# A change to a kernel

A Trainium2 kernel in raw Bass. Each change is traced through the code before it is run; then its result is given, and at the end why.

## The inputs

From the reference program:

~~~python
kernel_name = 'mk_lm_tower_d1_tok_ids768_r4_5d402c'
~~~

The reference program's inputs, by name, type and shape:

~~~text
x: int32 [2, 1024]
mask_BS_f1_0: float32 [2, 1024]
L0_tok_W3: float32 [64, 5, 3]
L0_tok_W5: float32 [64, 5, 5]
L0_tok_W7: float32 [64, 5, 7]
L0_tok_ln_gamma: float32 [192]
L0_tok_ln_beta: float32 [192]
L0_attn_qkv_w: float32 [2304, 192]
L0_attn_qkv_b: float32 [2304]
L0_attn_proj_w: float32 [192, 768]
L0_attn_proj_b: float32 [192]
L0_ffn_gumbel_weights: float32 [3]
L0_ffn_n1l_g: float32 [192]
L0_ffn_n1l_b: float32 [192]
L0_ffn_n1s_g: float32 [192]
L0_ffn_n1s_b: float32 [192]
L0_ffn_w_qkv: float32 [192, 576]
L0_ffn_w_proj: float32 [192, 192]
L0_ffn_b_proj: float32 [192]
L0_ffn_n2l_g: float32 [192]
L0_ffn_n2l_b: float32 [192]
L0_ffn_n2s_g: float32 [192]
L0_ffn_n2s_b: float32 [192]
L0_ffn_w_fc1: float32 [192, 768]
L0_ffn_b_fc1: float32 [768]
L0_ffn_w_fc2: float32 [768, 192]
L0_ffn_b_fc2: float32 [192]
~~~

## The kernel

This version passes the check below. Parts that the changes do not touch are left out, as marked.

~~~python
from contextlib import ExitStack
import concourse.bass as bass
from concourse import mybir
F32 = mybir.dt.float32
F32R = mybir.dt.float32r
BF16 = mybir.dt.bfloat16
I32 = mybir.dt.int32
ALU = mybir.AluOpType
ACT = mybir.ActivationFunctionType
AX = mybir.AxisListType
P = 128
B = 2
S = 1024
N = B * S
C = 192
CH = C - P
TB = N // P
KB = S // P
HALF = S // 2
H = 12
D1 = 64
D2 = 16
PAIRS = H // 2
MROW = 96
KC = MROW + 2
# ... lines 26 to 28 left out
F = 4 * C
FB = F // P
NROT = 3
NP = 4
def tower(nc, a, out):
    with ExitStack() as ctx:
        def sb(name, shape, dt=F32):
            return ctx.enter_context(nc.sbuf_tensor(name, shape, dt))
        def sem(name):
            return ctx.enter_context(nc.semaphore(name))
        PS = ctx.enter_context(nc.psum_tensor("PS", [P, 8, HALF], F32))
# ... lines 40 to 43 left out
        XAh = sb("XAh", [P, N], F32R)
        XAl = sb("XAl", [P, N], F32R)
        XC = sb("XC", [P, N], F32R)
        BIG = sb("BIG", [P, 12288])
        QK = sb("QK", [P, 8 * S], F32R)
        PA = sb("PA", [P, 6 * S])
        TQ = sb("TQ", [P, S])
        HH = sb("HH", [P, S], F32R)
        LL = sb("LL", [P, S], F32R)
        V1 = sb("V1", [P, B, KB, P])
        WRAW = sb("WRAW", [P, 2, 3, P])
        WH = sb("WH", [P, 2, 3, P], F32R)
        WL = sb("WL", [P, 2, 3, P], F32R)
        WP1 = sb("WP1", [P, 2, PAIRS, C])
        WP2 = sb("WP2", [MROW, B, 2, C])
        MZ = sb("MZ", [P, 2, KB, P], BF16)
# ... lines 60 to 66 left out
        STAT = sb("STAT", [P, TB, 6])
# ... lines 68 to 81 left out
        bias2 = sb("bias2", [P, B, C])
# ... lines 83 to 91 left out
        def q3_of(u):
            return QK[:, (u % 3) * S:(u % 3 + 1) * S]
        def k3_of(u):
            return QK[:, (3 + u % 3) * S:(4 + u % 3) * S]
        def prob(i):
            return PA[:, (i % NP) * S:(i % NP + 1) * S]
        def psum_of(u):
            return PA[:, (NP + u % 2) * S:(NP + 1 + u % 2) * S]
        OT = BIG[:, :].rearrange("p (b h x n) -> p b h x n", b=B, h=PAIRS, x=2)
        Y = BIG[:, 0:TB * C].rearrange("p (t c) -> p t c", t=TB)
        NT = BIG[:, TB * C:TB * C + TB * 2 * P].rearrange("p (t c) -> p t c", t=TB)
        V2W = D2 + 1
        V2 = BIG[:, 6144:6144 + B * KB * H * V2W].rearrange("p (b t h d) -> p b t h d", b=B, t=KB, h=H)
# ... lines 105 to 118 stand in the diff
        act_step = sem("act_step")
        pool_step = sem("pool_step")
        consts = sem("consts")
        conv_in = sem("conv_in")
# ... lines 123 to 132 left out
        wl_done = sem("wl_done")
        w_used = sem("w_used")
        b_ready = sem("b_ready")
        rowmax = sem("rowmax")
# ... lines 137 to 143 left out
        rec_done = sem("rec_done")
        ot_done = sem("ot_done")
# ... lines 146 to 149 left out
        proj_ready = sem("proj_ready")
        proj_used = sem("proj_used")
        w_loaded = sem("w_loaded")
# ... lines 153 to 166 stand in the diff
        fc2_used = sem("fc2_used")
        stored = sem("stored")
        nphase = {}
        def barrier(eng, name):
            nphase[name] = nphase.get(name, 0) + 1
            eng.drain().then_inc(phase_done, 1)
            eng.wait_ge(phase_done, 5 * nphase[name])
# ... lines 174 to 192 left out
        def key_of(tile):
            slot, kind, x, owner = tile
# ... lines 195 to 205 left out
                n = tile_no[var][key]
            return n + p * BODY if var == MID else n
        PV1 = NP + KB * 2 * H
# ... lines 209 to 214 stand in the diff
            for dst, src in [(PA[0:CONV_ROWS, 0:N].bitcast(I32), a["windows"]), (PA[0:CONV_ROWS, N:N + C], a["convw"]),
                             (vocab[:, :], a["vocab"]), (maskc[:, :], a["mask"]), (identF[:, :], a["ident"]),
                             (gcols[:, :, :, :, :].rearrange("p a b c d -> p (a b c d)"), a["gcols"]),
                             (qks[:, :], a["qks"]), (bvc[:, :], a["bvc"]), (b1c[:, :], a["b1c"]),
                             (WP1[:, :, :, :].rearrange("p a b c -> p (a b c)"), a["wp1"]),
                             (WP2[:, 0, :, :].rearrange("p b c -> p (b c)"), a["wp2"]),
                             (gw[:, :], a["gw"].partition_broadcast(P)),
                             (rows[:, :, :], a["rows"].partition_broadcast(P))]:
                sp.dma_start(dst, src).then_inc(loads, 16)
# ... lines 224 to 227 left out
            def move(k, nth):
                sp.wait_ge(ll_done, nth)
                mb, mc = moved_b[k % 2], moved_c[k % 2]
                for dst, src, sem_ in [(q_of(k)[0:D1], HH[0:D1], mb), (q_of(k)[D1:P], LL[0:D1], mb),
                                       (k_of(k)[0:D1], HH[D1:P], mb), (k_of(k)[D1:P], HH[D1:P], mb),
                                       (q2_of(k)[0:D1], HH[0:D1], mc), (k2_of(k)[0:D1], LL[D1:P], mc)]:
                    sp.dma_start(dst.bitcast(F32), src.bitcast(F32)).then_inc(sem_, 16)
            move(0, 1)
            move(1, 2)
            def body1(p, var):
                if var != LAST:
                    nth = sp.snap(p + 1) if var == MID else p + 1
                    sp.wait_ge(wl_done, nth)
# ... lines 241 to 250 left out
            body1(0, FIRST)
            with sp.Fori(1, PAIRS - 1) as p:
                body1(p, MID)
# ... lines 254 to 288 stand in the diff
                        keys_used = reg(R1 + it * 6 * ROT2 + PRO2 + ROT2 * (j + 1))
                        h = reg(3 * it + (j + 3) // 2)
                        sp.wait_ge(rot_ready, keys_used)
                        load3((j + 3) % 2, h, j)
            with sp.Fori(0, H // 3 - 1) as it:
                body2(it, False)
# ... lines 295 to 322 stand in the diff
            sp.wait_ge(stored, 16 * TB)
            barrier(sp, "sp")
        @block.gpsimd
        def _(pool):
            nc.gpsimd.memset(ones[:, :], 1.0).then_inc(consts, 1)
            nc.gpsimd.memset(MZ[:, :, :, :], 0.0).then_inc(consts, 1)
            pool.wait_ge(loads, 16 * 13)
            nc.gpsimd.tensor_scalar(WP2[:, 1, :, :], WP2[:, 0, :, :], gw[0:MROW, 0:1], None, ALU.mult).then_inc(pool_step, 1)
            nc.gpsimd.tensor_scalar(bias2[:, 1, :], rows[:, 3, :], gw[:, 0:1], None, ALU.mult).then_inc(pool_step, 1)
            nc.gpsimd.tensor_scalar(biasM[:, 1, :], rows[:, 4, :], gw[:, 0:1], None, ALU.mult).then_inc(pool_step, 1)
            nc.gpsimd.tensor_copy(bias2[:, 0, :], rows[:, 3, :]).then_inc(pool_step, 1)
# ... lines 334 to 336 left out
            pool.sem_inc(psum_step, NP)
            def body1(p, var):
                for j in range(4):
                    u = 4 * p + j
                    for i in range(1, KB):
                        pool.wait_ge(rot_done, number(var, p, (j, "C", 1, i)) + 1)
                        if i == 1:
                            pool.wait_ge(rec_done, 4 * u + 4)
                            nc.gpsimd.tensor_tensor(psum_of(j), prob(0), prob(1), ALU.add).then_inc(psum_step, 1)
                        else:
                            pool.wait_ge(psum_step, NP + 7 * u + i - 1)
                            nc.gpsimd.tensor_tensor(psum_of(j), prob(i), psum_of(j), ALU.add).then_inc(psum_step, 1)
            body1(0, FIRST)
            with pool.Fori(1, PAIRS - 1) as p:
# ... lines 351 to 360 stand in the diff
                stage_v(u % 2, u // 2, u)
            def body2(it, last):
                for j in range(6):
                    if not (last and j >= 3):
                        pool.wait_ge(pv_done, PV1 + KB * (6 * it + j + 1))
                        stage_v((j + 3) % 2, 3 * it + (j + 3) // 2, j)
# ... lines 367 to 380 stand in the diff
            act.wait_ge(loads, 16 * 13)
            for t in range(TB):
                act.wait_ge(conv_out, t // 2 * 2 + 2)
                nc.scalar.activation(HT[:, t, :], PS[:, t // 2, 256 * (t % 2):256 * (t % 2) + C], ACT.Identity,
                                     scale=maskc[:, t:t + 1]).then_inc(h0_ready, 1)
# ... lines 386 to 394 left out
            def transposed(stage):
                for g in range(4):
# ... lines 397 to 399 left out
                    for c, dst in ((0, XAh), (1, XC)):
                        nc.scalar.activation(dst[:, cols], PS[:, 2 * (g % 2) + c, :], ACT.Identity,
                                             scale=gcols[:, stage, g // 2, c, 0:1], bias=gcols[:, stage, g // 2, c, 1:2])\
# ... lines 403 to 405 left out
            act.sem_inc(o_copied, 1)
            def take(n):
                act.wait_ge(rot_ready, n + 1)
            def t_half(k, hh, hcol, n):
                take(n)
                nc.scalar.activation(TQ[:, HALF * hh:HALF * hh + HALF], rotT[k % NROT], ACT.Identity,
                                     scale=qks[:, 0:1], bias=qkbs[:, hcol:hcol + 1]).then_inc(rot_done, 1)
            def v_tile(k, b, part, n):
                take(n)
                blk = VBLK[part]
# ... lines 416 to 430 left out
            def body1(p, var):
                for j in range(4):
                    u = 4 * p + j
                    for tile in unit_tiles(j, var):
                        i, kind, x, owner = tile
# ... lines 436 to 446 left out
                        elif kind == "D":
                            take(n)
                            act.wait_ge(rec_done, 4 * (4 * p + owner) + 8)
# ... lines 450 to 458 left out
            def copy_o(u):
                act.wait_ge(pv_done, NP + KB * (u + 1))
                act.wait_ge(ot_done, 2 * u + 2)
                nc.scalar.activation(ORAW[:, :], psO, ACT.Copy).then_inc(o_copied, 1)
            body1(0, FIRST)
            with act.Fori(1, PAIRS - 1) as p:
                body1(p, MID)
            body1(PAIRS - 1, LAST)
            copy_o(4 * PAIRS - 1)
            barrier(act, "act")
            std()
            std()
# ... lines 471 to 491 stand in the diff
                nc.scalar.activation(q3_of(0)[MROW:MROW + 2, HALF * hh:HALF * hh + HALF], rotT[hh][MROW:MROW + 2, :],
                                     ACT.Copy).then_inc(rot_done, 1)
            def body2(it, last):
                for j in range(6):
                    u = 6 * it + j
                    k = ROT2 * j + PRO2
                    for i in range(KB):
                        if i == 7:
                            if not (last and j == 5):
                                for hh in range(2):
                                    act.wait_ge(rot_ready, base + it * 6 * ROT2 + k + 1)
                                    nc.scalar.activation(q3_of(j + 1)[MROW:MROW + 2, HALF * hh:HALF * hh + HALF],
                                                         rotT[k % NROT][MROW:MROW + 2, :], ACT.Copy).then_inc(rot_done, 1)
                                    k += 1
                        for hh in range(2):
                            act.wait_ge(rot_ready, base + it * 6 * ROT2 + k + 1)
                            if hh == 0:
                                act.wait_ge(pv_done, PV1 - NP + KB * u + i + 1)
                            nc.scalar.activation(prob(i)[:, HALF * hh:HALF * hh + HALF], rotT[k % NROT], ACT.Exp)\
                                .then_inc(rot_done, 1)
                            k += 1
# ... lines 513 to 519 stand in the diff
            barrier(act, "act")
            nh = 0
            for g in range(4):
                for e in range(1 if g < 2 else 3):
                    for m in range(FB):
# ... lines 525 to 532 left out
        def _(dve):
            cnt = [0]
            def link(ins):
                cnt[0] += 1
                ins.then_inc(dve_step, 1)
                dve.wait_ge(dve_step, cnt[0])
            def note(ins):
                cnt[0] += 1
                ins.then_inc(dve_step, 1)
            nln = [0]
            def stats(src, eps):
                for t in range(TB):
                    note(nc.vector.bn_stats(STAT[:, t, :], src[:, t, :]))
                dve.wait_ge(dve_step, cnt[0])
# ... lines 547 to 570 left out
            for i, heads, ch in ((1, HKEEP[1] * D2, KEEP[1]), (2, HKEEP[2] * D2, KEEP[2])):
# ... lines 572 to 577 left out
                dve.wait_ge(dve_step, cnt[0])
            dve.wait_ge(h0_ready, TB)
# ... lines 580 to 584 left out
            link(nc.vector.tensor_tensor(HT[:, :, :], HT[:, :, :], b3, ALU.add))
# ... lines 586 to 589 left out
            nx = [0]
            def transposed(stage):
                for g in range(4):
# ... lines 593 to 599 stand in the diff
                        dve.wait_ge(xt_high, 2 * (n - 1) + c + 1)
                        nc.vector.tensor_scalar(t[c], PS[:, 2 * (g % 2) + c, :], gcols[:, stage, g // 2, c, 0:1],
                                                gcols[:, stage, g // 2, c, 1:2], ALU.mult, ALU.add).then_inc(xt_t, 1)
                    dve.wait_ge(xt_t, 2 * n)
                    nc.vector.tensor_tensor(XAl[:, cols], t[0], XAh[:, cols].bitcast(F32), ALU.subtract).then_inc(xt_low, 1)
                    nc.vector.tensor_tensor(XC[64:P, cols], t[1][64:P], XC[64:P, cols].bitcast(F32), ALU.subtract)\
# ... lines 606 to 611 left out
            dve.wait_ge(dve_step, cnt[0])
            for i in range(2):
                nc.vector.memset(k2_of(i)[MROW:MROW + 2].bitcast(F32), 1.0).then_inc(consts, 1)
            barrier(dve, "dve")
            def split_w(p):
                dve.wait_ge(raw1, 32 * p + 32)
                nc.vector.tensor_scalar(qkbs[:, :], qkb[:, :], qks[:, 0:1], None, ALU.mult).then_inc(wh_done, 1)
                nc.vector.tensor_copy(WH[:, :, :, :], WRAW[:, :, :, :]).then_inc(wh_done, 1)
                dve.wait_ge(wh_done, 2 * p + 2)
                nc.vector.tensor_tensor(WL[:, :, :, :], WRAW[:, :, :, :], WH[:, :, :, :].bitcast(F32), ALU.subtract)\
                    .then_inc(wl_done, 1)
            def parts(u, n):
                dve.wait_ge(rot_done, n + 1)
                nc.vector.tensor_copy(HH[:, :], TQ[:, :]).then_inc(hh_done, 1)
                dve.wait_ge(hh_done, u + 1)
                nc.vector.tensor_tensor(LL[:, :], TQ[:, :], HH[:, :].bitcast(F32), ALU.subtract).then_inc(ll_done, 1)
# ... lines 628 to 657 left out
            def outputs(u, jj, pp):
                dve.wait_ge(o_copied, u + 2)
                dve.wait_ge(rec_done, 8 + 4 * (u + 1))
                for lo in range(2):
                    half = lo if jj % 2 == 0 else 1 - lo
                    s = slice(D1 * lo, D1 * lo + D1)
                    dst = OT[s, jj // 2, pp, half, :] if isinstance(pp, int) else \
# ... lines 665 to 702 left out
            dve.wait_ge(proj_ready, 1)
            link(nc.vector.tensor_tensor(bias1[:, :], PS[:, 7, 0:C], rows[:, 2, :], ALU.add))
            for t in range(TB):
                link(nc.vector.tensor_tensor(HT[:, t, :], HT[:, t, :], bias1[:, :], ALU.add))
                dve.wait_ge(proj_ready, t + 2)
                nc.vector.tensor_tensor(HT[:, t, :], PS[:, t % 7, 0:C], HT[:, t, :], ALU.add).then_inc(proj_used, 1)
            dve.wait_ge(proj_used, TB)
            stats(HT, 1e-5)
            normalise(Y, HT)
            stats(Y, 1e-5)
# ... lines 713 to 741 stand in the diff
                dve.sem_inc(o2_stored[i], 64)
            for n in range(AHEAD):
                row_max(n // KB, n % KB, KB * UB + n, UB + n // KB - 1)
                if n == KB - 1:
                    split_max(0, UB, KB * (UB + 1))
            def body2(it, last):
                for j in range(6):
                    u = 6 * it + j
                    for i in range(KB):
                        w = KB * j + i + AHEAD
                        if not (last and w >= 6 * KB):
                            row_max(w // KB, w % KB, it * 6 * KB + KB * UB + w, 6 * it + UB + w // KB - 1)
                            if w % KB == KB - 1:
# ... lines 755 to 761 stand in the diff
                nc.vector.tensor_copy(O2S[j % 2], psO[:, 0:256]).then_inc(o2_copied, 1)
# ... lines 763 to 779 stand in the diff
            twice()
            link(nc.vector.tensor_tensor(HT[:, :, :], HT[:, :, :], Y[:, :, :], ALU.add))
            for b in range(B):
                note(nc.vector.tensor_tensor(HT[:, KB * b:KB * b + KB, :], HT[:, KB * b:KB * b + KB, :],
                                             biasM[:, b, :].unsqueeze(1).broadcast_to([P, KB, C]), ALU.add))
            dve.wait_ge(dve_step, cnt[0])
# ... lines 786 to 802 stand in the diff
            barrier(dve, "dve")
        @block.tensor
        def _(pe):
            pe.wait_ge(conv_in, 1)
            pe.wait_ge(dve_step, 2)
            WS = WH[:, :, :, :].rearrange("p a b c -> p (a b c)")[0:CONV_ROWS, 0:C]
            for t in range(TB):
# ... lines 810 to 813 left out
            def transposed():
                n0 = nx[0]
                for g in range(4):
                    if g >= 2:
                        pe.wait_ge(xt_t, 2 * (n0 + g - 1))
                    for tb in range(4):
                        pe.transpose(PS[:, 2 * (g % 2), P * tb:P * tb + P], NT[:, 4 * g + tb, 0:P], identF[:, :])
                        c2 = NT[:, 4 * g + tb, P:2 * P]
                        mm = pe.transpose(PS[:, 2 * (g % 2) + 1, P * tb:P * tb + P], c2, identF[:, :])
                    mm.then_inc(tr_done, 1)
# ... lines 824 to 829 left out
            def a_tile(k, b, hd, hh):
                for c, (x, w, r) in enumerate(CHUNKS):
                    mm = pe.matmul(rotT[k % NROT], w[:, r, hd, :], x[:, S * b + HALF * hh:S * b + HALF * hh + HALF],
                                   start=(c == 0), stop=(c == len(CHUNKS) - 1))
                mm.then_inc(rot_ready, 1)
            def v_tile(k, b, part):
                for x_, t in enumerate(VBLK[part]):
                    for c, (x, w, r) in enumerate(CHUNKS):
                        mm = pe.matmul(rotT[k % NROT][:, P * x_:P * x_ + P], x[:, S * b + P * t:S * b + P * t + P],
                                       w[:, r, 2, :], start=(c == 0), stop=(c == len(CHUNKS) - 1))
                mm.then_inc(rot_ready, 1)
            def m_tile(k, j, hh):
                for i in range(4):
                    mm = pe.matmul(rotT[k % NROT][:, P * i:P * i + P], MZ[:, j % 2, 4 * hh + i, :], identB[:, :],
                                   start=True, stop=True)
                mm.then_inc(rot_ready, 1)
            def b_tile(q, k_, i, n):
                pe.wait_ge(rowmax, n - 1)
                for hh in range(2):
                    mm = pe.matmul(scoreB[i % 2][:, hh, :], q[:, P * i:P * i + P], k_[:, HALF * hh:HALF * hh + HALF],
# ... lines 850 to 860 left out
            for i in range(KB):
                if i < 2:
                    for hh in range(2):
                        mm = pe.matmul(scoreB[i % 2][:, hh, :], q_of(0)[:, P * i:P * i + P],
# ... lines 865 to 890 left out
            def body1(p, var):
                for j in range(4):
# ... lines 893 to 895 left out
                    for i in range(KB):
# ... lines 897 to 902 left out
                        for tile in (t for t in unit_tiles(j, var) if t[0] == i):
                            _, kind, x, owner = tile
# ... lines 905 to 941 left out
            pv_wait(3, KB - 1, PAIRS - 1, LAST)
# ... lines 943 to 947 left out
            for p in range(PAIRS):
                mm = pe.matmul(PS[:, 7, 0:C], bvc[:, p:p + 1].broadcast_to([P, P]), WP1[:, 0, p, :],
                               start=(p == 0), stop=(p == PAIRS - 1))
            mm.then_inc(proj_ready, 1)
            for t in range(TB):
                b, half, blk = t // KB, t % KB // 4, t % 4
                if t >= 7:
                    pe.wait_ge(proj_used, t - 6)
                for p in range(PAIRS):
                    mm = pe.matmul(PS[:, t % 7, 0:C], OT[:, b, p, half, P * blk:P * blk + P], WP1[:, half, p, :],
                                   start=(p == 0), stop=(p == PAIRS - 1))
                mm.then_inc(proj_ready, 1)
# ... lines 960 to 977 stand in the diff
                for c, (x, w, o) in enumerate(CH2):
# ... lines 979 to 992 stand in the diff
            def pv2(j, i, u):
                if i == 0:
                    pe.wait_ge(o2_copied, u + 1)
                    pe.wait_ge(v2s_ready, u + 1)
                for g in range(4):
                    mm = pe.matmul(psO[32 * g:32 * g + V2W, 0:256], V2S[:, j % 3, i, :], prob(i)[:, 256 * g:256 * g + 256],
                                   start=(i == 0), stop=(i == KB - 1))
                mm.then_inc(pv_done, 1)
            def body2(it, last):
                base = R1 + it * 6 * ROT2
                for j in range(6):
                    u = 6 * it + j
                    k = ROT2 * j + PRO2
                    for i in range(KB):
                        w = KB * j + i + AHEAD
# ... lines 1008 to 1014 stand in the diff
                            for hh in range(2):
                                pe.wait_ge(rot_done, base + k - NROT + 1)
                                m_tile(k, j + 1, hh)
                                k += 1
                        for hh in range(2):
                            pe.wait_ge(rot_done, base + k - NROT + 1)
                            mm = pe.matmul(rotT[k % NROT], k3_of(j)[0:KC, P * i:P * i + P],
                                           q3_of(j)[0:KC, HALF * hh:HALF * hh + HALF], start=True, stop=True)
                            mm.then_inc(rot_ready, 1)
# ... lines 1024 to 1031 left out
                            pv2(j - 1, KB - 1, u - 1)
                pe.wait_ge(rot_done, base + kk[1] + 1)
                pv2(5, KB - 1, 6 * it + 5)
            kk = [0, 0]
# ... lines 1036 to 1051 stand in the diff
            Mh, Ml = QK[:, 0:2 * F], QK[:, 2 * F:4 * F]
            Zh, Zl = QK[0:MROW, 4 * F:5 * F], QK[0:MROW, 5 * F:6 * F]
# ... lines 1054 to 1060 stand in the diff
                evals = [0] if g < 2 else [0, 1, 2]
                for e in evals:
                    chunks = (FULL, HALFW, THIRD)[e]
                    for m in range(FB):
                        if nh >= 4:
                            pe.wait_ge(fc1_used, nh - 3)
                        for c, (x, w, o) in enumerate(chunks):
                            mm = pe.matmul(PS[:, nh % 4, :], w[:, o + P * m:o + P * m + P], x[:, HALF * g:HALF * g + HALF],
                                           start=(c == 0), stop=(c == len(chunks) - 1))
                        mm.then_inc(fc1_ready, 1)
                        nh += 1
                pe.wait_ge(fc1_used, nh)
                for tb in range(4):
# ... lines 1074 to 1076 left out
                    for e in evals:
                        ch = KEEP[e]
                        w0 = 0 if g < 2 else (e + 1) * FB * C
                        for m in range(FB):
                            mm = pe.matmul(PS[:, 4 + tb, 0:ch], HB[:, e, m, P * tb:P * tb + P],
                                           PA[:, w0 + C * m:w0 + C * m + ch], start=(e == 0 and m == 0),
                                           stop=(e == evals[-1] and m == FB - 1), skip_group_check=True)
                    mm.then_inc(fc2_ready, 1)
# ... lines 1085 to 1153 left out
~~~

## The check

Each version is built for the chip and then run in the instruction-level simulator with its race detector on. The run must end, and the outputs must be finite and agree with the reference within bounds. A version can fail by a data race, a semaphore race, a deadlock, NaN or inf, wrong values, a read of memory that it has not written, or a refusal by the build. The simulator fills memory that was never written with NaN and refuses most reads of bytes that still belong to an earlier tile.

## Change 1, to the kernel above

~~~diff
--- before.py
+++ after.py
@@ -105,14 +105,23 @@
         O2S = [BIG[:, 9600 + 256 * i:9856 + 256 * i] for i in range(2)]
         HB = BIG[:, 3072:3072 + 3 * FB * HALF].rearrange("p (e m n) -> p e m n", e=3, m=FB)
         V2S = V1[:, 0, :, :].rearrange("p a b -> p (a b)")[:, 0:3 * KB * V2W].rearrange("p (u t d) -> p u t d", u=3, t=KB)
-        O2 = PA[0:MROW, 0:4 * S].rearrange("p (b g n) -> p b g n", b=B, g=2)
-        R2 = BIG[0:MROW, 6144:6144 + 4 * S].rearrange("p (b g n) -> p b g n", b=B, g=2)
-        D2T = BIG[0:MROW, 10496:10752]
-        R2T = BIG[0:MROW, 10752:11008]
-        QD = nc.dram_tensor("QD", [B, H, 4 * D2, S], F32, kind="Internal").ap()
-        KD = nc.dram_tensor("KD", [B, H, 4 * D2, S], F32, kind="Internal").ap()
+        O2U = [x[0:MROW, :].bitcast(F32).rearrange("p (g n) -> p g n", g=2) for x in (XAh, XAl)]
+        R2 = [x.rearrange("p (b n) -> p b n", b=B) for x in (XC[0:MROW, :].bitcast(F32), BIG[0:MROW, 7168:9216])]
+        O2 = BIG[0:MROW, 3072:3072 + 4 * S].rearrange("p (g b n) -> p g b n", g=2, b=B)
+        QB = 2 * H * 2
+        D2T = [BIG[0:QB, 10240 + 256 * g:10496 + 256 * g] for g in range(2)]
+        R2T = [BIG[0:QB, 10752 + 256 * g:11008 + 256 * g] for g in range(2)]
+        W2R = BIG[:, 9408:9408 + 6 * C]
+        W2h = QK[:, 6 * S:6 * S + 6 * C]
+        W2l = [QK[:, 6 * S + 6 * C:6 * S + 9 * C], WL[:, :, :, :].rearrange("p a b c -> p (a b c)")[:, 0:3 * C]]
+        HS = [HH[:, :], PA[:, 4 * S:5 * S].bitcast(F32R)]
+        LS = [LL[:, :], PA[:, 5 * S:6 * S].bitcast(F32R)]
+        M2 = [(m, b) for m in (0, 2, 1, 3) for b in range(B)]
+        XS = V1[:, :, :, :].rearrange("p b t d -> p (b t d)")
+        QD = nc.dram_tensor("QD", [B, H, 2 * D2, S], F32, kind="Internal").ap()
+        KD = nc.dram_tensor("KD", [B, H, 2 * D2, S], F32, kind="Internal").ap()
         OD = nc.dram_tensor("OD", [B, H, V2W, S], F32, kind="Internal").ap()
-        RD = nc.dram_tensor("RD", [4, B, H, S // 4], F32, kind="Internal").ap()
+        RD = nc.dram_tensor("RD", [2, B, H // 2, S], F32, kind="Internal").ap()
         phase_done = sem("phase_done")
         loads = sem("loads")
         dve_step = sem("dve_step")
@@ -153,14 +162,15 @@
         q2_ready = sem("q2_ready")
         q2_high = sem("q2_high")
         q2_low = sem("q2_low")
-        q2_stored = sem("q2_stored")
+        q2_stored = [sem(f"q2_stored{i}") for i in range(2)]
         loaded3 = [sem(f"loaded{i}") for i in range(3)]
         v2s_ready = sem("v2s_ready")
         sums_in = sem("sums_in")
         sums_out = sem("sums_out")
         o2_copied = sem("o2_copied")
         o2_stored = [sem(f"o2_stored{i}") for i in range(2)]
-        tail_dma = sem("tail_dma")
+        o2_in = sem("o2_in")
+        r2_in = sem("r2_in")
         fc1_ready = sem("fc1_ready")
         fc1_used = sem("fc1_used")
         fc2_ready = sem("fc2_ready")
@@ -209,6 +219,7 @@
         assert BODY % NROT == 0
         VBLK = [range(0, 3), range(3, 6), range(6, 8)]
         PRO2, ROT2 = 2, 2 * KB + 2
+        LOADS3 = 16 * 3
         AHEAD = 10
         @block.sync
         def _(sp):
@@ -254,35 +265,62 @@
             body1(PAIRS - 1, LAST)
             barrier(sp, "sp")
             barrier(sp, "sp")
-            barrier(sp, "sp")
-            sp.dma_start(PA[:, 0:2 * 3 * C], a["w2qkv"]).then_inc(w_loaded, 16)
-            for m in range(4):
-                for b in range(B):
-                    n = B * m + b
-                    sp.wait_ge(q2_high, 2 * n + 2)
-                    sp.wait_ge(q2_low, 2 * n + 2)
-                    g = m % 2
-                    for part, src in ((0, HH), (1, LL)):
-                        for s in ((0, 2), (1, 3))[part] if m < 2 else ((0, 1), (2, 3))[part]:
-                            dst = (QD if m < 2 else KD)[b, 6 * g:6 * g + 6, D2 * s:D2 * s + D2, :]
-                            for h in range(6):
-                                sp.dma_start(dst[h], src[D2 * h:D2 * h + D2, :].bitcast(F32)).then_inc(q2_stored, 16)
-                    sp.wait_ge(q2_stored, 16 * 24 * (n + 1))
+            sp.dma_start(W2R, a["w2qkv"]).then_inc(w_loaded, 16)
             barrier(sp, "sp")
             def load3(b, h, k):
-                sp.dma_start(q3_of(k)[0:4 * D2].bitcast(F32), QD[b, h]).then_inc(loaded3[k % 3], 16)
-                sp.dma_start(k3_of(k)[0:4 * D2].bitcast(F32), KD[b, h]).then_inc(loaded3[k % 3], 16)
-            for u in range(3):
-                load3(u % 2, u // 2, u)
+                sp.dma_start(q3_of(k)[0:4 * D2].bitcast(F32), QD[b, h].unsqueeze(0).broadcast_to([2, 2 * D2, S]))\
+                    .then_inc(loaded3[k % 3], 16)
+                for part in range(2):
+                    sp.dma_start(k3_of(k)[2 * D2 * part:2 * D2 * part + 2 * D2].bitcast(F32),
+                                 KD[b, h, D2 * part:D2 * part + D2].unsqueeze(0).broadcast_to([2, D2, S]))\
+                        .then_inc(loaded3[k % 3], 16)
+            for n, (m, b) in enumerate(M2):
+                sp.wait_ge(q2_high, 2 * n + 2)
+                sp.wait_ge(q2_low, 2 * n + 2)
+                dst = (QD if m < 2 else KD)[b, 6 * (m % 2):6 * (m % 2) + 6]
+                sp.dma_start(dst[:, 0:D2, :], HS[n % 2][0:MROW].bitcast(F32)).then_inc(q2_stored[n % 2], 16)
+                sp.dma_start(dst[:, D2:2 * D2, :], LS[n % 2][0:MROW].bitcast(F32)).then_inc(q2_stored[n % 2], 16)
+                if n == 3:
+                    for i in range(2):
+                        sp.wait_ge(q2_stored[i], 64)
+                    for u in range(3):
+                        load3(u % 2, u // 2, u)
+            for i in range(2):
+                sp.wait_ge(q2_stored[i], 128)
             def store2(nth, j, b, h):
                 sp.wait_ge(o2_copied, nth)
                 for g in range(4):
                     sp.dma_start(OD[b, h, :, 256 * g:256 * g + 256], O2S[j % 2][32 * g:32 * g + V2W, :])\
                         .then_inc(o2_stored[j % 2], 16)
+            def gather(g, h0, h1):
+                for b in range(B):
+                    sp.dma_start(O2U[b][D2 * h0:D2 * h1, g, :], OD[b, 6 * g + h0:6 * g + h1, 0:D2, :]).then_inc(o2_in, 16)
+            def sums(g):
+                for q in range(4):
+                    sp.dma_start(D2T[g][H * q:H * q + H, :],
+                                 OD[:, 6 * g:6 * g + 6, D2, 256 * q:256 * q + 256]).then_inc(sums_in, 16)
+            def reciprocals_out(g):
+                sp.wait_ge(rec_done, 8 + 4 * 2 * H + g + 1)
+                for q in range(4):
+                    sp.dma_start(RD[g, :, :, 256 * q:256 * q + 256], R2T[g][H * q:H * q + H, :]).then_inc(sums_out, 16)
+            def reciprocals_in(g):
+                sp.wait_ge(sums_out, 64 * g + 64)
+                for b in range(B):
+                    sp.dma_start(R2[g][:, b, :], RD[g, b].unsqueeze(1).broadcast_to([H // 2, D2, S])).then_inc(r2_in, 16)
             def body2(it, last):
                 def reg(value):
                     return value if last else sp.snap(value)
+                if last:
+                    for i in range(2):
+                        sp.wait_ge(o2_stored[i], 64 + 64 * 9)
+                    gather(0, 0, 6)
+                    gather(1, 0, 3)
+                    sums(0)
                 for j in range(7):
+                    if last and j == 3:
+                        reciprocals_out(0)
+                    if last and j == 5:
+                        reciprocals_in(0)
                     if j > 0:
                         store2(reg(6 * it + j + 1), j - 1, (j - 1) % 2, reg(3 * it + (j - 1) // 2))
                     if j < 6 and not (last and j >= 3):
@@ -295,28 +333,15 @@
             body2(H // 3 - 1, True)
             for i in range(2):
                 sp.wait_ge(o2_stored[i], 64 * (H + 1))
-            for b in range(B):
-                for g in range(2):
-                    for h in range(6):
-                        sp.dma_start(O2[D2 * h:D2 * h + D2, b, g, :], OD[b, 6 * g + h, 0:D2, :]).then_inc(tail_dma, 16)
-            for q in range(4):
-                sp.dma_start(D2T[2 * H * q:2 * H * q + 2 * H, :],
-                             OD[:, :, D2, 256 * q:256 * q + 256].rearrange("b h n -> (b h) n")).then_inc(sums_in, 16)
-            sp.wait_ge(rec_done, 8 + 4 * 2 * H + 1)
-            sp.dma_start(RD.rearrange("q b h n -> (q b h) n"), R2T).then_inc(sums_out, 16)
-            sp.wait_ge(sums_out, 16)
-            for b in range(B):
-                for g in range(2):
-                    for h in range(6):
-                        sp.dma_start(R2[D2 * h:D2 * h + D2, b, g, :].rearrange("p (q n) -> p q n", q=4),
-                                     RD[:, b, 6 * g + h, :].partition_broadcast(D2))\
-                            .then_inc(tail_dma, 16)
-            sp.wait_ge(tail_dma, 16 * 48)
+            gather(1, 3, 6)
+            sums(1)
+            sp.dma_start(PA[:, 4 * FB * C:4 * FB * C + 2 * F], a["wfc1"]).then_inc(w_loaded, 16)
+            sp.wait_ge(w_loaded, 32)
+            reciprocals_out(1)
+            reciprocals_in(1)
+            sp.dma_start(PA[:, 0:FB * C], a["wfc2"]).then_inc(w_loaded, 16)
             barrier(sp, "sp")
             barrier(sp, "sp")
-            barrier(sp, "sp")
-            sp.dma_start(PA[:, 0:FB * C], a["wfc2"]).then_inc(w_loaded, 16)
-            sp.dma_start(PA[:, 4 * FB * C:4 * FB * C + 2 * F], a["wfc1"]).then_inc(w_loaded, 16)
             for t in range(TB):
                 sp.wait_ge(fc2_used, t + 1)
                 sp.dma_start(out[P * t:P * t + P, :], HT[:, t, :]).then_inc(stored, 16)
@@ -351,10 +376,17 @@
                 body1(p, MID)
             body1(PAIRS - 1, LAST)
             barrier(pool, "pool")
+            for i in range(3):
+                nc.gpsimd.memset(q3_of(i)[D1:P].bitcast(F32), 0.0).then_inc(consts, 1)
+                nc.gpsimd.memset(k3_of(i)[D1:P].bitcast(F32), 0.0).then_inc(consts, 1)
+            pool.wait_ge(consts, 4 + 6)
+            for i in range(3):
+                nc.gpsimd.memset(k3_of(i)[MROW:MROW + 2].bitcast(F32), 1.0).then_inc(consts, 1)
             barrier(pool, "pool")
             barrier(pool, "pool")
             nc.gpsimd.memset(V2[:, :, :, :, D2:V2W], 1.0).then_inc(consts, 1)
-            barrier(pool, "pool")
+            pool.wait_ge(q2_high, 16 + TB)
+            pool.wait_ge(consts, 4 + 9 + 1)
             def stage_v(b, h, k):
                 nc.gpsimd.tensor_copy(V2S[:, k % 3, :, :], V2[:, b, :, h, :]).then_inc(v2s_ready, 1)
             for u in range(3):
@@ -367,14 +399,13 @@
             with pool.Fori(0, H // 3 - 1) as it:
                 body2(it, False)
             body2(H // 3 - 1, True)
-            barrier(pool, "pool")
-            barrier(pool, "pool")
-            barrier(pool, "pool")
             pool.wait_ge(w_loaded, 48)
             w = PA[:, 0:FB * C]
             for i in range(3):
                 nc.gpsimd.tensor_scalar(PA[:, (i + 1) * FB * C:(i + 2) * FB * C], w, gw[:, i:i + 1], None, ALU.mult)\
                     .then_inc(pool_step, 1)
+            barrier(pool, "pool")
+            barrier(pool, "pool")
             barrier(pool, "pool")
         @block.scalar
         def _(act):
@@ -471,21 +502,18 @@
             barrier(act, "act")
             transposed(1)
             barrier(act, "act")
-            for m in range(4):
-                for b in range(B):
-                    for hh in range(2):
-                        n = 2 * (B * m + b) + hh
-                        act.wait_ge(q2_ready, n + 1)
-                        if hh == 0 and n:
-                            act.wait_ge(q2_stored, 16 * 24 * (B * m + b))
-                        nc.scalar.activation(HH[0:MROW, HALF * hh:HALF * hh + HALF], PS[0:MROW, n % 4, :], ACT.Identity,
-                                             scale=0.25 if m < 2 else 1.0).then_inc(q2_high, 1)
+            for n, (m, b) in enumerate(M2):
+                for hh in range(2):
+                    act.wait_ge(q2_ready, 2 * n + hh + 1)
+                    if hh == 0 and n >= 2:
+                        act.wait_ge(q2_stored[n % 2], 32 * (n // 2))
+                    nc.scalar.activation(HS[n % 2][0:MROW, HALF * hh:HALF * hh + HALF], PS[0:MROW, (2 * n + hh) % 4, :],
+                                         ACT.Identity, scale=0.25 if m < 2 else 1.0).then_inc(q2_high, 1)
             for t in range(TB):
                 act.wait_ge(q2_ready, 16 + t + 1)
                 nc.scalar.activation(V2[:, t // KB, t % KB, :, 0:D2],
                                      PS[:, 4 + t % 4, 0:C].rearrange("p (h d) -> p h d", h=H), ACT.Copy)\
                     .then_inc(q2_high, 1)
-            barrier(act, "act")
             base = R1
             for hh in range(2):
                 act.wait_ge(rot_ready, base + hh + 1)
@@ -513,7 +541,6 @@
             with act.Fori(0, H // 3 - 1) as it:
                 body2(it, False)
             body2(H // 3 - 1, True)
-            barrier(act, "act")
             std()
             barrier(act, "act")
             transposed(2)
@@ -593,7 +620,7 @@
                     nx[0] += 1
                     n = nx[0]
                     cols = slice(HALF * g, HALF * g + HALF)
-                    t = [PA[:, (2 * (g % 2) + c) * HALF:(2 * (g % 2) + c + 1) * HALF] for c in range(2)]
+                    t = [XS[:, (2 * (g % 2) + c) * HALF:(2 * (g % 2) + c + 1) * HALF] for c in range(2)]
                     if g >= 2:
                         dve.wait_ge(xt_low, 2 * (n - 2))
                     for c in range(2):
@@ -713,29 +740,22 @@
             normalise(NT, Y)
             twice()
             barrier(dve, "dve")
+            dve.wait_ge(w_loaded, 16)
+            link(nc.vector.tensor_copy(W2h, W2R))
+            for i in range(2):
+                s = slice(3 * C * i, 3 * C * i + 3 * C)
+                nc.vector.tensor_tensor(W2l[i], W2R[:, s], W2h[:, s].bitcast(F32), ALU.subtract).then_inc(wl_done, 1)
             transposed(1)
             barrier(dve, "dve")
-            dve.wait_ge(w_loaded, 16)
-            raw = PA[:, 0:6 * C]
-            W2h, W2l = QK[:, 0:6 * C], QK[:, 2048:2048 + 6 * C]
-            link(nc.vector.tensor_copy(W2h, raw))
-            nc.vector.tensor_tensor(W2l, raw, W2h.bitcast(F32), ALU.subtract).then_inc(wl_done, 1)
-            for n in range(16):
-                dve.wait_ge(q2_high, n + 1)
-                hh = n % 2
-                if hh == 0 and n:
-                    dve.wait_ge(q2_stored, 16 * 24 * (n // 2))
-                s = slice(HALF * hh, HALF * hh + HALF)
-                nc.vector.scalar_tensor_tensor(out=LL[0:MROW, s], in0=PS[0:MROW, n % 4, :], scalar=0.25 if n < 8 else 1.0,
-                                               in1=HH[0:MROW, s].bitcast(F32), op0=ALU.mult, op1=ALU.subtract)\
-                    .then_inc(q2_low, 1)
-            barrier(dve, "dve")
-            for i in range(3):
-                note(nc.vector.memset(q3_of(i)[D1:P].bitcast(F32), 0.0))
-                note(nc.vector.memset(k3_of(i)[D1:P].bitcast(F32), 0.0))
-            dve.wait_ge(dve_step, cnt[0])
-            for i in range(3):
-                nc.vector.memset(k3_of(i)[MROW:MROW + 2].bitcast(F32), 1.0).then_inc(consts, 1)
+            for n, (m, b) in enumerate(M2):
+                for hh in range(2):
+                    dve.wait_ge(q2_high, 2 * n + hh + 1)
+                    if hh == 0 and n >= 2:
+                        dve.wait_ge(q2_stored[n % 2], 32 * (n // 2))
+                    s = slice(HALF * hh, HALF * hh + HALF)
+                    nc.vector.scalar_tensor_tensor(out=LS[n % 2][0:MROW, s], in0=PS[0:MROW, (2 * n + hh) % 4, :],
+                                                   scalar=0.25 if m < 2 else 1.0, in1=HS[n % 2][0:MROW, s].bitcast(F32),
+                                                   op0=ALU.mult, op1=ALU.subtract).then_inc(q2_low, 1)
             UB = 2 * H
             dve.sem_inc(o2_copied, 1)
             for i in range(2):
@@ -755,7 +775,19 @@
                                 split_max(w // KB, 6 * it + UB + w // KB, it * 6 * KB + KB * UB + w + 1)
                         if i == 0 and j > 0:
                             copy_o2(6 * it, j - 1)
+                    if last and j == 1:
+                        sums_to_reciprocals(0)
+                    if last and j == 4:
+                        scale_outputs(0)
                 copy_o2(6 * it, 5)
+            def sums_to_reciprocals(g):
+                dve.wait_ge(sums_in, 64 * (g + 1))
+                nc.vector.reciprocal(R2T[g], D2T[g]).then_inc(rec_done, 1)
+            def scale_outputs(g):
+                dve.wait_ge(o2_in, (64, 96)[g])
+                dve.wait_ge(r2_in, 32 * (g + 1))
+                for b in range(B):
+                    nc.vector.tensor_tensor(O2[:, g, b, :], O2U[b][:, g, :], R2[g][:, b, :], ALU.mult).then_inc(ot_done, 1)
             def copy_o2(u0, j):
                 dve.wait_ge(pv_done, PV1 + KB * (u0 + j + 1))
                 dve.wait_ge(o2_stored[j % 2], u0 * 32 + 64 * (j // 2) + 64)
@@ -763,17 +795,25 @@
             with dve.Fori(0, H // 3 - 1) as it:
                 body2(it, False)
             body2(H // 3 - 1, True)
-            dve.wait_ge(sums_in, 64)
-            nc.vector.reciprocal(R2T, D2T).then_inc(rec_done, 1)
-            barrier(dve, "dve")
             for b in range(B):
-                for g in range(2):
-                    nc.vector.tensor_tensor(O2[:, b, g, :], O2[:, b, g, :], R2[:, b, g, :], ALU.mult).then_inc(ot_done, 1)
+                note(nc.vector.tensor_tensor(Y[:, KB * b:KB * b + KB, :], Y[:, KB * b:KB * b + KB, :],
+                                             bias2[:, b, :].unsqueeze(1).broadcast_to([P, KB, C]), ALU.add))
+            sums_to_reciprocals(1)
+            dve.wait_ge(w_loaded, 32)
+            raw = PA[:, 4 * FB * C:4 * FB * C + 2 * F]
+            Mh, Ml = QK[:, 0:2 * F], QK[:, 2 * F:4 * F]
+            Zh, Zl = QK[0:MROW, 4 * F:5 * F], QK[0:MROW, 5 * F:6 * F]
+            link(nc.vector.tensor_copy(Mh, raw))
+            link(nc.vector.tensor_tensor(Ml, raw, Mh.bitcast(F32), ALU.subtract))
+            scale_outputs(1)
+            dve.wait_ge(dve_step, cnt[0])
             for t in range(TB):
-                b = t // KB
-                link(nc.vector.tensor_tensor(Y[:, t, :], Y[:, t, :], bias2[:, b, :], ALU.add))
                 dve.wait_ge(proj_ready, TB + 1 + t + 1)
                 nc.vector.tensor_tensor(Y[:, t, :], PS[:, t % 8, 0:C], Y[:, t, :], ALU.add).then_inc(proj_used, 1)
+            note(nc.vector.memset(Zh[64:MROW].bitcast(F32), 0.0))
+            note(nc.vector.memset(Zl[64:MROW].bitcast(F32), 0.0))
+            note(nc.vector.tensor_copy(Zh[0:64], Mh[0:64, 0:F].bitcast(F32)))
+            note(nc.vector.tensor_copy(Zl[0:64], Ml[0:64, 0:F].bitcast(F32)))
             dve.wait_ge(proj_used, 2 * TB)
             stats(Y, 1e-5)
             normalise(NT, Y)
@@ -786,17 +826,6 @@
             barrier(dve, "dve")
             transposed(2)
             barrier(dve, "dve")
-            dve.wait_ge(w_loaded, 48)
-            raw = PA[:, 4 * FB * C:4 * FB * C + 2 * F]
-            Mh, Ml = QK[:, 0:2 * F], QK[:, 2 * F:4 * F]
-            Zh, Zl = QK[0:MROW, 4 * F:5 * F], QK[0:MROW, 5 * F:6 * F]
-            link(nc.vector.tensor_copy(Mh, raw))
-            link(nc.vector.tensor_tensor(Ml, raw, Mh.bitcast(F32), ALU.subtract))
-            note(nc.vector.memset(Zh[64:MROW].bitcast(F32), 0.0))
-            note(nc.vector.memset(Zl[64:MROW].bitcast(F32), 0.0))
-            note(nc.vector.tensor_copy(Zh[0:64], Mh[0:64, 0:F].bitcast(F32)))
-            link(nc.vector.tensor_copy(Zl[0:64], Ml[0:64, 0:F].bitcast(F32)))
-            nc.vector.memset(STAT[:, 0, 0:1], 0.0).then_inc(wl_done, 1)
             for t in range(TB):
                 dve.wait_ge(fc2_ready, t + 1)
                 nc.vector.tensor_tensor(HT[:, t, :], PS[:, 4 + t % 4, 0:C], HT[:, t, :], ALU.add).then_inc(fc2_used, 1)
@@ -960,18 +989,16 @@
             barrier(pe, "pe")
             transposed()
             barrier(pe, "pe")
-            W2h, W2l = QK[:, 0:6 * C], QK[:, 2048:2048 + 6 * C]
-            CH2 = [(XAh, W2h, 0), (XAl, W2h, 0), (XAh, W2l, 0), (XC, W2h, 3 * C), (XC, W2l, 3 * C)]
-            pe.wait_ge(wl_done, PAIRS + 1)
-            for m in range(4):
-                for g in range(4):
-                    n = 4 * m + g
-                    if n >= 4:
-                        pe.wait_ge(q2_low, n - 3)
-                    for c, (x, w, o) in enumerate(CH2):
-                        mm = pe.matmul(PS[0:MROW, n % 4, :], w[:, o + MROW * m:o + MROW * m + MROW],
-                                       x[:, HALF * g:HALF * g + HALF], start=(c == 0), stop=(c == 4))
-                    mm.then_inc(q2_ready, 1)
+            CH2 = [(XAh, W2h, 0), (XAl, W2h, 0), (XAh, W2l[0], 0), (XC, W2h, 3 * C), (XC, W2l[1], 0)]
+            pe.wait_ge(wl_done, PAIRS + 2)
+            for n in range(16):
+                m, b = M2[n // 2]
+                if n >= 4:
+                    pe.wait_ge(q2_low, n - 3)
+                for c, (x, w, o) in enumerate(CH2):
+                    mm = pe.matmul(PS[0:MROW, n % 4, :], w[:, o + MROW * m:o + MROW * m + MROW],
+                                   x[:, S * b + HALF * (n % 2):S * b + HALF * (n % 2) + HALF], start=(c == 0), stop=(c == 4))
+                mm.then_inc(q2_ready, 1)
             for t in range(TB):
                 if t >= 4:
                     pe.wait_ge(q2_high, 16 + t - 3)
@@ -979,14 +1006,15 @@
                     mm = pe.matmul(PS[:, 4 + t % 4, 0:C], x[:, P * t:P * t + P], w[:, o + 2 * C:o + 3 * C],
                                    start=(c == 0), stop=(c == 4))
                 mm.then_inc(q2_ready, 1)
-            barrier(pe, "pe")
             UB = 2 * H
-            pe.wait_ge(consts, 7 + 1)
+            pe.wait_ge(consts, 4 + 9 + 1)
+            pe.wait_ge(q2_low, 16)
             for n in range(AHEAD):
                 if n % KB == 0:
-                    pe.wait_ge(loaded3[n // KB], 32)
+                    pe.wait_ge(loaded3[n // KB], LOADS3)
                 b_tile(q3_of(n // KB), k3_of(n // KB), n % KB, KB * UB + n)
             pe.wait_ge(mz_ready, UB + 2)
+            pe.wait_ge(q2_high, 16 + TB)
             for hh in range(2):
                 m_tile(hh, 0, hh)
             pe.wait_ge(rot_done, R1 + PRO2)
@@ -1008,7 +1036,7 @@
                         if not (last and w >= 6 * KB):
                             un = w // KB
                             if w % KB == 0:
-                                pe.wait_ge(loaded3[un % 3], it * 64 + 32 * (un // 3 + 1))
+                                pe.wait_ge(loaded3[un % 3], it * 2 * LOADS3 + LOADS3 * (un // 3 + 1))
                             b_tile(q3_of(un), k3_of(un), w % KB, it * 6 * KB + KB * UB + w)
                         if i == 7 and not (last and j == 5):
                             pe.wait_ge(mz_ready, UB + u + 3)
@@ -1036,16 +1064,21 @@
             with pe.Fori(0, H // 3 - 1) as it:
                 body2(it, False)
             body2(H // 3 - 1, True)
-            barrier(pe, "pe")
-            pe.wait_ge(ot_done, 2 + 2 * 2 * H + 4)
+            pe.wait_ge(rowmax, KB * 2 * UB)
+            pe.wait_ge(o2_copied, 2 * H + 1)
+            pe.wait_ge(ot_done, 2 + 2 * UB + 2)
+            def proj2(t, g):
+                b, blk = t // KB, t % KB
+                return pe.matmul(PS[:, t % 8, 0:C], O2[:, g, b, P * blk:P * blk + P], WP2[:, b, g, :],
+                                 start=(g == 0), stop=(g == 1))
+            for t in range(8):
+                proj2(t, 0)
+            pe.wait_ge(ot_done, 2 + 2 * UB + 4)
             for t in range(TB):
-                b, blk = t // KB, t % KB
                 if t >= 8:
                     pe.wait_ge(proj_used, TB + t - 7)
-                for g in range(2):
-                    mm = pe.matmul(PS[:, t % 8, 0:C], O2[:, b, g, P * blk:P * blk + P], WP2[:, b, g, :],
-                                   start=(g == 0), stop=(g == 1))
-                mm.then_inc(proj_ready, 1)
+                    proj2(t, 0)
+                proj2(t, 1).then_inc(proj_ready, 1)
             barrier(pe, "pe")
             transposed()
             barrier(pe, "pe")
@@ -1054,7 +1087,6 @@
             FULL = [(XAh, Mh, 0), (XAl, Mh, 0), (XAh, Ml, 0), (XC, Mh, F), (XC, Ml, F)]
             HALFW = [(XAh[0:MROW], Mh[0:MROW], 0), (XAl[0:MROW], Mh[0:MROW], 0), (XAh[0:MROW], Ml[0:MROW], 0)]
             THIRD = [(XAh[0:MROW], Zh, 0), (XAl[0:MROW], Zh, 0), (XAh[0:MROW], Zl, 0)]
-            pe.wait_ge(wl_done, PAIRS + 2)
             pe.wait_ge(pool_step, 5 + 3)
             nh = 0
             for g in range(4):
~~~

### Trace

1. Hunks in order.
- Buffers: O2U aliases XAh/XAl. R2 aliases XC and BIG 7168:9216. O2 moves to BIG 3072:7168. D2T and R2T are 48 rows in BIG 10240:11264. W2R is BIG 9408:10560, and W2h/W2l sit in QK 6144:7872 and WL. HS/LS use HH/LL and PA 4S:6S. XS is V1. QD/KD are 32 rows, RD is [2,B,6,S].
- Semaphores: q2_stored is split in two, tail_dma becomes o2_in and r2_in, LOADS3=48.
- sp: early W2 load, merged stores, early load3, gather/sums/reciprocals inside the last body2, earlier MLP weight loads.
- pool: takes over the q3/k3 memsets and has a new wait before stage_v.
- act, dve: M2 order, one barrier fewer before phase 2 and one fewer after it; dve also gets early sums and scaling, and early Mh/Zh.
- pe: CH2 offsets, new waits for the removed barriers, split proj2.

2. Barriers. Does each engine still arrive equally often? From the one after body1 LAST, sp has 3, then 2, then the final one. Pool has 3, then 3. Act has 3, then 2 around `transposed(2)`, with its last in the omitted tail. Dve and pe follow the same 3+2+final shape, each losing one before phase 2 and one after. Counts match on the printed lines.

3. W2 load. `sp.dma_start(W2R, ...)` follows barrier 2, after the projection has read OT in BIG. NT ends at 3072+4096=7168 and V2 at 6144+3264=9408, so 9408:10560 is free. Dve waits w_loaded 16 and links the W2h copy; each W2l[i] takes 576 columns. QK use ends at 7872 of 8192, and WL has 768 columns. CH2 uses W2l[1] at offset 0 and W2h at 3C, with the V slice ending 576 past that offset in each.

4. Pool memsets. They come after barrier 1, on QK 0:6144 rows 64:128, when phase 1 is finished. consts: 4 earlier (the old wait was 7+1=4+3+1), +6=10, then the wait, +3, then V2 ones: 14 = 4+9+1. Pe waits for 14 before b_tile. V2 ones are written after barrier 3, when the NT overlap at 6144:7168 is dead.

5. QKV stores. M2 = (0,0),(0,1),(2,0),(2,1),(1,0),(1,1),(3,0),(3,1). n=0 and n=2 put 64 on q2_stored[0], n=1 and n=3 put 64 on [1]; then heads 0..5 of Q and K are in DRAM. load3 for u=0..2 reads heads 0 and 1, while later stores write heads 6..11. Act and dve at n=2 wait 32 and at n=7 wait 96 on [1]: slot n-2 is fully stored, and no DMA of n itself can contribute. Final totals are 128 each. PA 4S:6S is clear of prob, which ends at 4S.

6. Layout values. q3 rows become [qh, ql, qh, ql] and k3 rows [kh, kh, kl, kl], which gives all four products, as before. Three DMAs give 48 per load. Pe waits `it*96+48*(un//3+1)`: two loads per slot per trip, so it agrees.

7. Do the DMA operands fit? HS [96,S] goes to [6,16,S], and [2,32,S] to [64,S]. Element counts and order agree, and the SBUF side keeps partitions in dim 0. The Trainium skill does not say that differing grouping is refused. This stays a builder risk.

8. Barrier removed before phase 2. Banks 0..3 are released by q2_low 16, because each dve read follows the act read of that tile. Banks 4..7 are released by q2_high 32, waited before m_tile. Is scoreB in banks 0..3? The PSUM names are in left-out lines, so that cannot be settled here; the split of the waits is coherent with scoreB in 0..3 and rotT/psO above. Pool waits q2_high 32 and consts 14 before stage_v, which covers both writers of V2. V2S overlays XS, whose last use precedes barrier 3.

9. Last trip. 24 units, 18 stored: nine per slot gives 64+576=640, the value waited. Unit 18 is b=0, h=9, so heads 0..8 are complete; gather(0,0,6), gather(1,0,3) and sums(0) read only those. XAh/XAl are free by then. sums(0) strides over both b while units 18.. write b=0 heads 9..11; the addressed bytes are disjoint.

10. Deadlock? Dve at the end of j=1 waits sums_in 64, issued at the start of sp's last trip. Sp at j=3 waits rec_done 8+96+1, reached by that reciprocal; the loads of units 21..23 were issued at j=0..2. Dve at the end of j=4 waits r2_in 32. To get there sp must pass store2 of local unit 3 at j=4, whose copy is dve's j=4, i=0, ahead of the wait; then reciprocals_in(0) needs sums_out 64, already under way. The cycle does not form.

11. Could o2_in 64 be met by the third gather? That gather needs 64*13 on both o2_stored, hence copy_o2 of unit 23, which dve issues after scale_outputs(0). The increments cannot mix. sums_in 64/128, sums_out 64/128 and r2_in 32/64 are similarly separated.

12. O2 g=0 is BIG 3072:5120, outside V2, so writing it at j=4 is harmless while V2 lives. g=1 (5120:7168) and R2[1] (7168:9216) overlap V2 but follow all units; o2_stored chains back through pv_done and v2s_ready to stage_v. R2[0] in XC comes after every V-tile read.

13. Tail. wfc1 goes to PA 4608:6144 after q2_stored 128; sp waits w_loaded 32 before issuing wfc2, so dve's 32 is exact. wfc2 and pool's copies overwrite prob only after o2_stored is complete. Mh..Zl lie in QK 0:4608, after dve has seen every pv_done, which follows pe's q3/k3 reads. The barriers replace the removed wl_done wait.

14. proj2. Pe waits rowmax 8*48=384, o2_copied 25 and ot_done 52: all eight banks are released, rotT through the rot_done wait before the last pv2. Eight groups stay open in eight different banks, so no start flag clears another group. g=1 waits ot_done 54. At t=8 proj_used 17 means tile 0 was read. Y with bias is waited through dve_step before the additions. Index O2[:, g, b] pairs with WP2[:, b, g], as formerly.

15. Weighing. No certain fault appears. The riskiest new access is the DMA/dve work inside the last trip, closed by `o2_stored >= 64 + 64 * 9` and the ordering of o2_in. What remains is the unseen PSUM map and the builder's view of regrouped DMA shapes. The forecast is a pass.

Verdict before the run: it passes the check (chance of passing: 80 in 100).

### Result

The version passed the check.

## Why change 1 passed

A near version failed with a data race:

~~~text
RaceCondition: Single-core race (core 0)
READ(BIG) without proper synchronization with prior op WRITE(BIG) which is Pool instruction #190, but this READ is only synchronized with Pool instructions through #189.
Prior Instruction I-1051 :  PL Memset wait:S[phase_done]>=25 out=[dt.float32@BIG_set+6160:[[12288, 128], [17, 192]]] mode=Const constant=1065353216  update:S[consts]++1
Current Instruction I-1053 :  PL TensorCopy wait:S[q2_high]>=32 out=[dt.float32@V1_set:[[2048, 128], [1, 136]]] in=[dt.float32@BIG_set+6144:[[12288, 128], [204, 8], [1, 17]]]  update:S[v2s_ready]++1
~~~

From that version to this one:

~~~diff
--- before.py
+++ after.py
@@ -387,4 +387,5 @@
             nc.gpsimd.memset(V2[:, :, :, :, D2:V2W], 1.0).then_inc(consts, 1)
             pool.wait_ge(q2_high, 16 + TB)
+            pool.wait_ge(consts, 4 + 9 + 1)
             def stage_v(b, h, k):
                 nc.gpsimd.tensor_copy(V2S[:, k % 3, :, :], V2[:, b, :, h, :]).then_inc(v2s_ready, 1)
@@ -744,7 +745,5 @@
             for i in range(2):
                 s = slice(3 * C * i, 3 * C * i + 3 * C)
-                note(nc.vector.tensor_tensor(W2l[i], W2R[:, s], W2h[:, s].bitcast(F32), ALU.subtract))
-            dve.wait_ge(dve_step, cnt[0])
-            dve.sem_inc(wl_done, 1)
+                nc.vector.tensor_tensor(W2l[i], W2R[:, s], W2h[:, s].bitcast(F32), ALU.subtract).then_inc(wl_done, 1)
             transposed(1)
             barrier(dve, "dve")
@@ -992,5 +991,5 @@
             barrier(pe, "pe")
             CH2 = [(XAh, W2h, 0), (XAl, W2h, 0), (XAh, W2l[0], 0), (XC, W2h, 3 * C), (XC, W2l[1], 0)]
-            pe.wait_ge(wl_done, PAIRS + 1)
+            pe.wait_ge(wl_done, PAIRS + 2)
             for n in range(16):
                 m, b = M2[n // 2]
~~~

The place where this could most easily break is Pool's own handoff through `V2`. Pool writes the ones column with `memset(V2[:, :, :, :, D2:V2W], 1.0)`, ScalarE fills `0:D2`, and Pool's `stage_v` copies all 17 columns into `V2S`. With the old barrier in front of `stage_v` gone, semaphores must cover both writers.

`pool.wait_ge(q2_high, 16 + TB)` reaches 32 only through ScalarE's work and says nothing of the memset. `pool.wait_ge(consts, 4 + 9 + 1)` covers it: 4 earlier increments, 6 zero memsets, 3 ones memsets and the `V2` memset make 14, so 14 cannot be reached without that last one.

The near version lacks this line. Its message names exactly the pair: the Pool Memset I-1051 writing BIG from 6160, and the TensorCopy I-1053 reading BIG from 6144, waiting only on `q2_high>=32` and synchronised only through Pool instruction #189, while the memset is #190.

The deciding rule comes from the message: a Pool read needs synchronization with an earlier Pool write of the same bytes; here, with the barrier gone, a completed wait gives it. The Trainium skill's GPSIMD engine reference agrees that an instruction's completion gates only what waits on its semaphore and does not hold back the next Pool instruction. The chip was not run.

The trace in hindsight. The forecast was right. Step 8 decided it: it requires both `q2_high` 32 and `consts` 14 before `stage_v` and says these cover both writers of `V2`; step 4's count to 14 is correct. One statement in step 8 is false: "XS, whose last use precedes barrier 3". `XS` holds the temporaries of every `transposed(stage)`, so `transposed(2)` writes it again after phase 2, behind a later barrier. Step 9 also names too little: units 18 to 23 alternate between b=0 and b=1, so they write heads 9..11 of both; these bytes are still disjoint from the heads 0..5 that `sums(0)` reads. The pass settles, for build and simulator, the doubt of step 7 about regrouped DMA shapes and of step 8 about the PSUM map, which rested on left-out lines.

To carry over. When a barrier between a Pool write and a Pool read of the same buffer is removed, check that a wait or an explicit drain covers the Pool write, and a wait the other engine's writes; where the wait relies on the Pool write's own completion increment, as here, count that semaphore so the target needs that increment.
